# A change to a kernel

A Trainium2 kernel in Tile for eight cores. Each change is traced through the code before it is run; then its result is given, and at the end why.

## The kernel

This version passes the check below. Parts that the changes do not touch are left out, as marked.

~~~python
import numpy as np
import ml_dtypes
from concourse import mybir
F32 = mybir.dt.float32
BF = mybir.dt.bfloat16
ACTF = mybir.ActivationFunctionType
ALU = mybir.AluOpType
AX = mybir.AxisListType
NK = 77
CW = 8 * NK
HB = 4 * NK
PADW = 128 + 2 * NK + 128
EPS = 1e-5
TBL_LN_EXP = 6
TBL_SILU = 18
TBL_COST = 1300.0
TBL_WAIT = 600.0
WINDOW = 80.0
def input_shard_spec():
    b = ("core_a", "core_b")
    return {"x": (b, "hbm", None), "ctx_768": (b, None, None)}
class Thread:
    def __init__(self, gen, prio, t):
        self.gen, self.prio, self.t, self.req = gen, prio, t, None
        self.pend = t
class Planner:
    def __init__(self, slots):
        self.free = {"PE": 0.0, "ACT": 0.0, "DVE": 0.0, "POOL": 0.0, "SP": 0.0}
        self.slots = dict(slots)
        self.events = {}
        self.threads = []
        self.cur = None
        self.table = TBL_LN_EXP
        self.on_table = None
    def add(self, gen, prio, t=0.0):
        self.threads.append(Thread(gen, prio, t))
    def fire(self, name):
        self.events[name] = max(self.cur.t, self.cur.pend)
    def rel(self, tag):
        self.slots[tag] += 1
    def step(self, th):
        self.cur = th
        try:
            th.req = next(th.gen)
        except StopIteration:
            self.threads.remove(th)
    def start_of(self, th):
        r = th.req
        if r[0] == "op":
            t = max(th.t, self.free[r[1]])
            if r[1] == "ACT" and r[4] and r[4] != self.table:
                t = max(t, th.t + TBL_WAIT) + TBL_COST
            return t
        if r[0] == "fill":
            if len(self.threads) == 1:
                return 0.0
            if self.slots["tp"] < 1:
                return None
            return self.free[r[1]] + (r[3] if self.free[r[1]] else 0.0)
        if r[0] == "acq":
            return th.t if self.slots[r[1]] > 0 else None
        if r[0] == "ev":
            return max(th.t, self.events[r[1]]) if r[1] in self.events else None
        if r[0] == "join":
            return max(th.t, th.pend)
        raise ValueError(r)
    def run(self):
        for th in list(self.threads):
            self.step(th)
        now = 0.0
        while self.threads:
            best, cand = None, []
            for th in self.threads:
                s = self.start_of(th)
                if s is not None:
                    cand.append((s, th.prio, th))
            assert cand, [(t.prio, t.req) for t in self.threads]
            best = min(cand, key=lambda c: c[:2])
            eng = best[2].req[1] if best[2].req[0] == "op" else None
            if eng:
                near = [c for c in cand if c[2].req[0] == "op" and c[2].req[1] == eng and c[0] <= best[0] + WINDOW]
                best = min(near, key=lambda c: (c[1], c[0]))
            s, _, th = best
            r = th.req
            now = max(now, s)
            if r[0] == "op":
                if r[1] == "ACT" and r[4] and r[4] != self.table:
# ... lines 88 to 90 left out
                if r[5]:
                    th.pend = max(th.pend, s + r[2] + r[3])
                else:
                    th.t = s + r[2] + r[3]
            elif r[0] == "fill":
# ... lines 96 to 98 left out
            elif r[0] == "acq":
                self.slots[r[1]] -= 1
                th.t = max(s, now)
            else:
                th.t = s
            self.step(th)
def pe(cols, n=1, a=False):
    return ("op", "PE", n * max(25.0, cols * 0.53), 200.0, None, a)
def act(n, psum=True, tbl=None, a=False):
    return ("op", "ACT", (n + (61 if psum else 112)) / 1.2, 170.0, tbl, a)
def dve(n, mode=1, ptr=0, a=False):
    return ("op", "DVE", n / 0.96 / mode + 68 + 59 * ptr, 140.0, None, a)
def pool(n, a=False):
    return ("op", "POOL", 90 + n * 1.85, 150.0, None, a)
def acq(tag):
    return ("acq", tag)
def ev(name):
    return ("ev", name)
JOIN = ("join",)
def kernel(tc, ins, outs):
    nc = tc.nc
    V, S, G, T = nc.vector, nc.scalar, nc.gpsimd, nc.tensor
    out = outs[0]
    bfn = ml_dtypes.bfloat16
    ident_np = np.eye(128, dtype=np.float32)
    sel_np = np.zeros((128, CW), np.float32)
    for h in range(8):
        sel_np[h, h * NK : (h + 1) * NK] = 1.0
    cf_np = np.zeros((128, 136), np.float32)
    cf_np[:, 0:128] = ident_np
    for p in range(128):
        cf_np[p, 128 + p // 16] = 1.0
    hone_np = np.zeros((128, 5, 8), np.float32)
    for j in range(5):
        for p in range(128):
            if j * 128 + p < CW:
                hone_np[p, j, (j * 128 + p) // NK] = 1.0
    ident_d = nc.inline_tensor(ident_np.astype(bfn), name="c_ident")
    cf_d = nc.inline_tensor(cf_np, name="c_f")
    sel_d = nc.inline_tensor(sel_np.astype(bfn), name="c_sel")
    hone_d = nc.inline_tensor(hone_np.astype(bfn), name="c_hone")
    wscr = nc.dram_tensor("w_scr", [2, 8, 256], BF)
    def nosync(later, earlier, why):
        tc.add_manual_dep(
            later.ins,
            earlier.ins.name,
            mybir.DependencyInfo(mybir.DependencyClass.NoSync, mybir.DependencyReason.DATA),
            reason=why,
        )
    def load_table(set_id):
        i = S.add_instruction(
            mybir.InstLoadActFuncSet(
                name=nc.get_next_instruction_name(),
                engine=mybir.EngineType.Activation,
                ins=[],
                outs=[],
                act_func_set_id=set_id,
            )
        )
        return i
    def tab(i):
        return i
    PL = Planner({"sc": 2, "tp": 2, "o": 2, "a2": 4, "sg": 3, "e": 3, "eT": 3, "y": 2, "q": 2, "xn": 3})
    PL.on_table = load_table
    with (
        tc.sbuf_pool(name="w", bufs=1) as P,
        tc.sbuf_pool(name="wk", bufs=2) as W,
        tc.psum_pool(name="ps", bufs=1) as PS,
    ):
        _n = [0]
        def sb(shape, dt, name, tag=None):
            if tag:
                return P.tile(shape, dt, name=name, tag=tag, bufs=1)
            return P.tile(shape, dt, name=name)
        def wk(shape, dt, tag, bufs=2):
            _n[0] += 1
            return W.tile(shape, dt, name=f"{tag}_{_n[0]}", tag=tag, bufs=bufs)
        def psum(tag, bufs, shape, dt):
            _n[0] += 1
            return PS.tile(shape, dt, name=f"{tag}_{_n[0]}", tag=tag, bufs=bufs)
        def sc_t():
            return psum("sc", 2, [128, 2, 512], F32)
        def tp_t(shape, dt):
            return psum("tp", 2, shape, dt)
        def o_t(shape):
            return psum("o", 2, shape, F32)
        kbd = sb([128, 2, 8, NK], BF, "kbd")
        vo = sb([128, 2, 5, 256], BF, "vo")
        def load(eng, shape, dt, name, src, dst=None):
            t = sb(shape, dt, name)
            eng.dma_start(out=t[:], in_=src)
            return t
        def rows(nm, p):
            return ins[nm][:].rearrange("(k p) n -> p k n", p=p)
        SP, GP, AC = nc.sync, nc.gpsimd, nc.scalar
        x = load(SP, [128, 4, 256], BF, "x", ins["x"][0].rearrange("(p i) d -> p i d", i=4))
        ctx = load(SP, [NK, 192], BF, "ctx", ins["ctx_768"][0])
        ident = load(AC, [128, 128], BF, "ident", ident_d[:])
        wkk = sb([96, 2, 1024], BF, "wkk")
        wkk_dma = AC.dma_start(out=wkk[:], in_=rows("L0_xattn_Wk", 96))
        wqT = sb([128, 8, 256], BF, "wqT")
        SP.dma_start_transpose(out=wqT[:], in_=ins["L0_xattn_Wq"][:])
        nosync(load_table(TBL_LN_EXP), wkk_dma, "loads first")
        junk_in = sb([128, 512], BF, "junk_in")
        V.memset(junk_in[:], 0.0)
        G.memset(kbd[:], 0.0)
        wv = load(SP, [96, 2, 1024], BF, "wv", rows("L0_xattn_Wv", 96))
        wo = load(SP, [128, 8, 256], BF, "wo", rows("L0_xattn_Wo", 128))
        vbd = sb([128, 8, PADW], BF, "vbd")
        G.memset(vbd[:], 0.0)
        sel = load(GP, [128, CW], BF, "sel", sel_d[:])
        G.memset(vo[96:128, :, 4, :], 0.0)
        vbd1 = sb([128, 2, 640], BF, "vbd1")
        G.memset(vbd1[:], 0.0)
        nc.gpsimd.dma_start(out=vo[104:105, 1, 4, :], in_=ins["L0_xattn_bo"][:].unsqueeze(0))
        gw = load(GP, [8, 256], BF, "gw", ins["L0_ffn_gate_w"][:])
        cf = load(GP, [128, 136], F32, "cf", cf_d[:])
        identf, hmask = cf[:, 0:128], cf[:, 128:136]
        ws1T = sb([128, 2, 768], BF, "ws1T")
        SP.dma_start_transpose(out=ws1T[:], in_=ins["L0_ffn_Ws1"][:])
        ws2T = sb([128, 3, 256], BF, "ws2T")
        SP.dma_start_transpose(out=ws2T[:], in_=ins["L0_ffn_Ws2"][:])
        w1T = sb([128, 2, 2, 1536], BF, "w1T", "w1T_gath")
        def load_w1(e):
            for yg in range(2):
                SP.dma_start_transpose(
                    out=w1T[:, :, yg, e * 192 : (e + 1) * 192],
                    in_=ins["L0_ffn_W1"][e, yg * 192 : (yg + 1) * 192, :],
                )
        for e in range(3):
            load_w1(e)
        w2 = sb([128, 2, 8, 192], BF, "w2")
        for k in range(2):
            SP.dma_start(
                out=w2[:, k], in_=ins["L0_ffn_W2"][:, k * 128 : (k + 1) * 128, :].rearrange("e p h -> p e h")
            )
        wk1 = load(SP, [96, 2, 256], BF, "wk1", rows("L1_xattn_Wk", 96))
        wv1 = load(SP, [96, 2, 256], BF, "wv1", rows("L1_xattn_Wv", 96))
        bv = load(SP, [128, 2], BF, "bv", ins["L1_xattn_bv"][:].rearrange("(k p) -> p k", p=128))
        wf = load(SP, [128, 2, 256], BF, "wf", rows("L1_ffn_weight", 128))
        brow = {}
        def load_row(nm):
            brow[nm] = load(SP, [128, 256], BF, "b_" + nm, ins[nm][:].partition_broadcast(128))
        load_row("L1_xattn_bk")
        hone = load(SP, [128, 5, 8], BF, "hone", hone_d[:])
        wq1 = load(SP, [128, 2, 256], BF, "wq1", rows("L1_xattn_Wq", 128))
        bqc = load(SP, [128, 2], BF, "bqc", ins["L1_xattn_bq"][:].rearrange("(k p) -> p k", p=128))
        wo1 = load(SP, [128, 2, 256], BF, "wo1", rows("L1_xattn_Wo", 128))
        for nm in ("L1_xattn_bq", "L1_xattn_bo", "L1_xattn_ln_gamma", "L1_xattn_ln_beta", "L1_ffn_bias"):
            load_row(nm)
        for e in range(3, 6):
            load_w1(e)
        w2T = sb([128, 12, 256], BF, "w2T")
        for k in range(2):
            SP.dma_start_transpose(
                out=w2T[:, :, k * 128 : (k + 1) * 128], in_=w2[:, k].rearrange("p e h -> p (e h)")
            )
        for e in range(6, 8):
            load_w1(e)
        eps_t = sb([128, 1], F32, "eps_t")
        V.memset(eps_t[:], EPS)
        ones_f = sb([1, 128], F32, "ones_f")
        V.memset(ones_f[:], 1.0)
        NEN = 3
        en_buf = [sb([128, 640], BF, f"en{i}") for i in range(2 * NEN)]
        for q_, t in enumerate(en_buf):
            V.memset(t[:, CW:640], 0.0)
            if q_ % 2:
                V.memset(t[:, CW : CW + 1], 1.0)
        NMT = 6
        mt_n = [0]
        mt_buf = [sb([128, 128], BF, f"mTb{i}") for i in range(NMT)]
        for t in mt_buf:
            V.memset(t[:], 0.0)
        xnT = sb([128, 2, 512], BF, "xnT")
        ctxT = sb([96, 2, NK], BF, "ctxT")
        m0 = sb([128, 2, 2, CW], BF, "m0")
        x1 = sb([128, 4, 256], F32, "x1")
        xn1T = sb([128, 2, 512], BF, "xn1T")
        gwT = sb([128, 2, 8], BF, "gwT")
        x2 = sb([128, 4, 256], F32, "x2")
        x3 = sb([128, 4, 256], F32, "x3")
        z = sb([128, 4, 256], F32, "z")
        am = sb([128, 4], F32, "am")
        xn2T = sb([128, 2, 512], BF, "xn2T")
        qT = sb([128, 2, 512], BF, "qT")
        zT = sb([128, 2, 512], F32, "zT")
        az = sb([128, 2, 512], F32, "az")
        wTh = [sb([8, 256], BF, f"wTh{h}") for h in range(2)]
        wb = [sb([128, 12, 256], BF, f"wb{h}") for h in range(2)]
        kbd1 = sb([128, 2, 8, NK], BF, "kbd1")
        vb1 = sb([128, 2, 5, 8, 17], BF, "vb1")
        wfT = sb([128, 2, 256], BF, "wfT")
        wscl = sb([128, 2], F32, "wscl")
        def rstd(src, bias=True, cost=1):
            l = wk([128, 1], F32, "lnv", 6)
            r = wk([128, 1], F32, "rstd", 8)
            yield act(1, False, TBL_LN_EXP)
            if bias:
                tab(S.activation(l[:], src, ACTF.Ln, bias=eps_t[:]))
            else:
                tab(S.activation(l[:], src, ACTF.Ln))
            yield act(1, False, TBL_LN_EXP)
            tab(S.activation(r[:], l[:], ACTF.Exp, scale=-0.5))
            return r
        def ln_stats(src):
            st = wk([128, 6], F32, "st", 6)
            mv = wk([128, 2], F32, "mv", 8)
            yield dve(256)
            V.bn_stats(st[:], src)
            yield dve(8)
            V.bn_aggr(mv[:], st[:])
            r = yield from rstd(mv[:, 1:2])
            return mv, r
        def ln_to_T(src, dstT, i, eng="ACT"):
            mv, r = yield from ln_stats(src)
            yield acq("xn")
            xn = wk([128, 256], BF, "xn", 3)
            yield dve(256, 2, 2)
            V.tensor_scalar(xn[:], src, mv[:, 0:1], r[:], ALU.subtract, ALU.mult)
            yield from transpose_pair(xn, dstT, i, eng)
        def transpose_pair(xn, dstT, i, eng="ACT"):
            yield acq("tp")
            yield pe(128, 2)
            tp = tp_t([128, 2, 128], BF)
            for k in range(2):
                T.transpose(tp[:, k], xn[:, k * 128 : (k + 1) * 128], ident[:])
            PL.rel("xn")
            d = dstT[:, :, i * 128 : (i + 1) * 128]
            if eng == "ACT":
                yield act(256)
                S.copy(d, tp[:])
            else:
                yield dve(256)
                V.tensor_copy(d, tp[:])
            PL.rel("tp")
        def pre_ctx():
            yield ("op", "SP", 0.0, 2300.0, None, False)
            yield acq("tp")
            yield pe(128, 2)
            tp = tp_t([96, 2, NK + 1], BF)
            for k in range(2):
                T.transpose(tp[:, k, :NK], ctx[:, k * 96 : (k + 1) * 96], ident[:NK, :NK])
            yield dve(154)
            V.tensor_copy(ctxT[:], tp[:, :, :NK])
            PL.rel("tp")
            PL.fire("ctxT")
        def pre_kv(w_, is_v, t0):
            yield ("op", "SP", 0.0, t0, None, False)
            yield ev("ctxT")
            for b_ in range(2):
# ... lines 350 to 352 left out
                for q_ in range(4):
                    p = b_ * 4 + q_
                    for k in range(2):
                        T.matmul(
                            kp[:, q_ * NK : (q_ + 1) * NK],
                            w_[:, k, p * 128 : (p + 1) * 128],
                            ctxT[:, k],
                            start=k == 0,
                            stop=k == 1,
                        )
                for hh in range(2):
                    src = kp[hh * 64 : hh * 64 + 64, :].rearrange("p (a c) -> p a c", c=NK)
                    sl = slice(b_ * 4, b_ * 4 + 4)
                    if is_v:
                        d = vbd[hh * 64 : hh * 64 + 64, sl, 128 + hh * NK : 128 + (hh + 1) * NK]
                        yield act(HB)
                        S.copy(d, src)
                    else:
                        d = kbd[hh * 64 : hh * 64 + 64, hh, sl, :]
                        if hh:
                            yield act(HB, a=True)
                            S.mul(d, src, 0.125)
                        else:
                            yield dve(HB, a=True)
                            V.tensor_scalar(d, src, 0.125, None, ALU.mult)
                yield JOIN
                PL.rel("o")
                PL.fire(f"vbd{b_}" if is_v else f"kbd{b_}")
        def pre_m(c, f):
            yield ("op", "SP", 0.0, 5000.0, None, False)
# ... lines 383 to 386 left out
            for q_ in range(4):
                p = c * 4 + q_
                T.matmul(
                    mp[:, q_ // 2, (q_ % 2) * 154 : (q_ % 2 + 1) * 154],
                    wqT[:, p, f * 128 : (f + 1) * 128],
                    kbd[:, :, p],
                    start=True,
# ... lines 394 to 396 left out
            if f:
                yield act(CW)
                S.copy(d, mp[:, :, 0:HB])
            else:
                yield dve(CW)
                V.tensor_copy(d, mp[:, :, 0:HB])
            PL.rel("sc")
            PL.fire(f"m{c}{f}")
        def pre_vo(c):
            yield ev(f"vbd{c}")
            for j0 in (0, 2, 4):
                gl = []
                for j in range(j0, min(j0 + 2, 5)):
                    r0 = j * 128
                    rn = min(128, CW - r0)
                    gl.append((j, r0, rn, [g for g in range(4) if g * 154 < r0 + rn and (g + 1) * 154 > r0]))
                yield acq("o")
                yield pe(256, sum(len(g[3]) for g in gl))
                vp = o_t([128, 2, 256])
                for q_, (j, r0, rn, gs) in enumerate(gl):
                    for n, g in enumerate(gs):
                        lo = r0 - 154 * g + 128
                        T.matmul(
                            vp[:rn, q_],
                            vbd[:, c * 4 + g, lo : lo + rn],
                            wo[:, c * 4 + g],
                            start=n == 0,
                            stop=n == len(gs) - 1,
                        )
                if j0 < 4:
                    yield act(512)
                    S.copy(vo[:, c, j0 : j0 + 2], vp[:])
                else:
                    yield act(256)
                    S.copy(vo[:104, c, 4], vp[:104, 0])
                PL.rel("o")
            PL.fire(f"vo{c}")
        def pre_x(i):
            yield ("op", "SP", 0.0, 2300.0, None, False)
            yield from ln_to_T(x[:, i], xnT, i)
            PL.fire(f"xn{i}")
        def pre_gate():
            yield ("op", "SP", 0.0, 15000.0, None, False)
            yield acq("tp")
            yield pe(64, 2)
            tp = tp_t([128, 2, 8], BF)
            for k in range(2):
                T.transpose(tp[:, k], gw[:, k * 128 : (k + 1) * 128], ident[:8, :8])
            yield dve(16)
            V.tensor_copy(gwT[:], tp[:])
            PL.rel("tp")
            PL.fire("gwT")
        def max_and_exp(bt, dst, scale=None):
            nm = wk([128, 8], BF, "nm", 6)
            yield dve(CW)
            V.tensor_reduce(
                nm[:].rearrange("p (b h) -> p b h", b=2),
                bt[:, :, 0:HB].rearrange("p b (h k) -> p b h k", k=NK),
                AX.X,
                ALU.max,
                negate=True,
            )
# ... lines 459 to 477 left out
            yield act(CW, True, TBL_LN_EXP)
            d = dst.rearrange("p (b n) -> p b n", b=2)
            if scale is None:
                tab(S.activation(d, bt[:, :, 0:HB], ACTF.Exp))
            else:
                tab(S.activation(d, bt[:, :, 0:HB], ACTF.Exp, scale=scale))
            PL.rel("sc")
        def to_eT(en):
            yield acq("tp")
            yield pe(128, 5)
            tp = tp_t([128, 5, 128], BF)
            for j in range(5):
                T.transpose(tp[:, j], en[:, j * 128 : (j + 1) * 128], ident[:])
            yield acq("eT")
            eT = wk([128, 5, 128], BF, "eT", 3)
            yield act(640)
            S.copy(eT[:], tp[:])
            PL.rel("tp")
            return eT
        NP = 4
        def attn0_chunk(i, c, o):
# ... lines 499 to 527 left out
            yield pool(NP * NK, a=True)
            G.tensor_tensor(n3[:, 8 - NP :], e3[:, 8 - NP :], rb[:, 8 - NP :], ALU.mult)
            yield dve((8 - NP) * NK, a=True)
            V.tensor_tensor(n3[:, 0 : 8 - NP], e3[:, 0 : 8 - NP], rb[:, 0 : 8 - NP], ALU.mult)
            yield JOIN
            PL.rel("e")
            eT = yield from to_eT(en)
            yield ev(f"vo{c}")
            if c == 0:
                yield acq("o")
                o[0] = o_t([128, 256])
            else:
                yield ev(f"o0_{i}")
            yield pe(256, 5)
# ... lines 542 to 545 left out
        def attn0_tail(i, o):
            yield ev(f"o1_{i}")
            yield dve(256)
            V.tensor_tensor(x1[:, i], o[0][:], x[:, i], ALU.add)
            PL.rel("o")
            yield from ln_to_T(x1[:, i], xn1T, i)
            PL.fire(f"xn1_{i}")
        def router(h):
# ... lines 554 to 568 left out
            for q_ in range(2):
                yield dve(8)
                V.max(top[:, q_], lg[:, q_])
            ls = wk([128, 2, 8], F32, "ls")
            yield dve(16)
            V.tensor_tensor(ls[:], lg[:], top[:, :, 0:1].broadcast_to([128, 2, 8]), ALU.subtract)
            le = wk([128, 2, 8], F32, "le")
            yield act(16, False, TBL_LN_EXP)
# ... lines 577 to 586 left out
            yield dve(16)
            V.tensor_tensor(kp[:], kp[:], le[:], ALU.mult)
            wd = wk([128, 2, 8], BF, "wd")
            yield dve(16)
            V.tensor_tensor(wd[:], kp[:], rs[:].unsqueeze(2).broadcast_to([128, 2, 8]), ALU.mult)
            yield acq("tp")
            yield pe(128, 2)
# ... lines 594 to 599 left out
            yield ("op", "SP", 2200.0, 0.0, None, False)
            nc.sync.dma_start(out=wscr[h], in_=wTh[h][:])
            yield ("op", "SP", 1800.0, 2500.0, None, False)
            for lo, t0, par in ((0, 0, 0), (0, 1, 0), (64, 0, 0), (64, 1, 1), (0, 2, 1), (64, 2, 1)):
                if t0 != 1:
                    if lo:
                        continue
                    nc.sync.dma_start(
                        out=wb[h][:, t0::3, :], in_=wscr[h][par::2].unsqueeze(0).broadcast_to([128, 4, 256])
                    )
                else:
                    nc.sync.dma_start(
                        out=wb[h][lo : lo + 64, 1::3, :],
                        in_=wscr[h][par::2].unsqueeze(0).broadcast_to([64, 4, 256]),
# ... lines 614 to 616 left out
        def ffn_w1(t, k, yg):
            if t < 3:
                c0 = yg * 384 + t * 128
                return ws1T[:, k, c0 : c0 + 128]
            u = t - 3
            return w1T[:, k, yg, u * 128 : (u + 1) * 128]
        def ffn_group(h, gi, acc):
            g = groups[gi]
# ... lines 625 to 645 left out
            yield dve(256 * n)
            V.tensor_tensor(a2[:, 0 : 256 * n], hp[:, 0, 0 : 256 * n], sg[:, 0 : 256 * n], ALU.mult)
            PL.rel("sc")
            PL.rel("sg")
            ex = [q_ for q_, t in enumerate(g) if t >= 3]
            if ex:
# ... lines 652 to 655 left out
                V.tensor_tensor(
                    a2[:, c0:c1],
                    a2[:, c0:c1],
                    wb[h][:, t0 : t0 + len(ex), :].rearrange("p a b -> p (a b)"),
                    ALU.mult,
                )
            if gi == 0:
                yield acq("o")
                acc[0] = o_t([128, 2, 256])
                V.memset(acc[0][:], 0.0)
            else:
                yield ev(f"acc{h}_{gi-1}")
            yield pe(256, 2 * n)
            for q_, t in enumerate(g):
                w2s = ws2T[:, t] if t < 3 else w2T[:, t - 3]
                for i in range(2):
                    T.matmul(
# ... lines 673 to 681 left out
        def ffn_tail(h, acc):
            yield ev(f"acc{h}_7")
            for q_ in range(2):
                i = 2 * h + q_
                yield dve(256)
                V.tensor_tensor(x2[:, i], acc[0][:, q_], x1[:, i], ALU.add)
                PL.fire(f"x2_{i}")
            PL.rel("o")
        def pre1():
# ... lines 691 to 718 left out
            PL.rel("o")
            yield dve(2)
            V.tensor_copy(bqf[:], bqc[:])
            hm_b = hmask.unsqueeze(2).broadcast_to([128, 8, NK])
            for f in range(2):
                yield pool(CW)
                G.tensor_tensor(
                    vbd1[:, f, 0:CW].rearrange("p (h k) -> p h k", k=NK),
                    vt1s[:, f].unsqueeze(1).broadcast_to([128, 8, NK]),
                    hm_b,
                    ALU.mult,
                )
            ksq = wk([NK, 256], F32, "ksq", 1)
            kss = wk([NK, 1], F32, "kss", 1)
            yield act(256, False)
            S.activation(ksq[:], k1[:], ACTF.Square, accum_out=kss[:])
            yield dve(1)
            V.tensor_scalar(kss[:], kss[:], 1e-24, None, ALU.max)
            kl = wk([NK, 1], F32, "kl", 1)
            yield act(1, False, TBL_LN_EXP)
            tab(S.activation(kl[:], kss[:], ACTF.Ln))
            kr = wk([NK, 1], F32, "kr", 1)
            yield act(1, False, TBL_LN_EXP)
            tab(S.activation(kr[:], kl[:], ACTF.Exp, scale=-0.5))
            k1n = wk([NK, 256], BF, "k1n", 1)
            yield dve(256, 2, 1)
            V.tensor_scalar(k1n[:], k1[:], kr[:], None, ALU.mult)
            yield acq("tp")
            yield pe(128, 2)
            kt = tp_t([128, 2, NK + 1], BF)
            for f in range(2):
                T.transpose(kt[:, f, :NK], k1n[:, f * 128 : (f + 1) * 128], ident[:NK, :NK])
            k1T = wk([128, 2, NK + 1], F32, "k1T", 1)
            yield dve(154)
            V.tensor_copy(k1T[:, :, 0:NK], kt[:, :, 0:NK])
            PL.rel("tp")
            for f in range(2):
                yield pool(CW)
                G.tensor_tensor(
                    kbd1[:, f], k1T[:, f, 0:NK].unsqueeze(1).broadcast_to([128, 8, NK]), hm_b, ALU.mult
                )
            for f in range(2):
                for j0, nj in ((0, 4), (4, 1)):
                    yield acq("o")
                    yield pe(128, nj)
                    vp = o_t([128, 4, 128])
                    for j in range(nj):
                        T.matmul(
                            vp[:, j],
                            vbd1[:, f, (j0 + j) * 128 : (j0 + j + 1) * 128],
                            ident[:],
                            start=True,
                            stop=True,
                        )
                    yield act(nj * 128)
                    S.copy(
                        vb1[:, f, j0 : j0 + nj, :, 0:16], vp[:, 0:nj].rearrange("p j (h d) -> p j h d", d=16)
                    )
                    PL.rel("o")
                yield pool(40)
                G.tensor_copy(vb1[:, f, :, :, 16], hone[:])
            PL.fire("pre1")
        def scale_chain(src, tag):
            t_ = wk([128, 1], F32, tag + "t", 1)
            V.tensor_reduce(t_[:], src, AX.X, ALU.max)
            V.tensor_scalar(t_[:], t_[:], 1e-12, None, ALU.max)
            V.reciprocal(t_[:], t_[:])
            s_ = wk([128, 1], F32, tag + "s", 1)
            V.tensor_scalar(s_[:], t_[:], 448.0, 448.0, ALU.mult, ALU.min)
            i_ = wk([128, 1], F32, tag + "i", 1)
            V.reciprocal(i_[:], s_[:])
            return s_, i_
        def quant(dst, src, asrc, s_, shape, tag):
            t_ = wk(shape, F32, tag + "t", 2)
            V.tensor_scalar(t_[:], asrc, s_[:], 1.5 * 2.0**14, ALU.mult, ALU.max)
            w_ = wk(shape, F32, tag + "w", 2)
            V.scalar_tensor_tensor(w_[:], src, s_[:], t_[:], ALU.mult, ALU.add)
            V.tensor_tensor(w_[:], w_[:], t_[:], ALU.subtract)
            V.tensor_scalar(dst, w_[:], 448.0, -448.0, ALU.min, ALU.max)
        wq_state = {}
        def pre_w():
            yield ("op", "SP", 0.0, 24000.0, None, False)
            wabs = wk([128, 1], F32, "wabs", 1)
            yield dve(512)
            V.tensor_reduce(wabs[:], wf[:], AX.XY, ALU.max, apply_absolute_value=True)
            yield acq("tp")
            yield pe(512)
            tp = tp_t([1, 128], F32)
            T.transpose(tp[:], wabs[:], identf)
            row = wk([1, 1], F32, "wrow", 1)
            yield dve(128)
            V.tensor_reduce(row[:], tp[:], AX.X, ALU.max)
            PL.rel("tp")
            yield acq("tp")
            yield pe(25)
            bc = tp_t([128, 1], F32)
            T.matmul(bc[:], ones_f[:], row[:], start=True, stop=True)
            yield dve(1, a=True)
            s_, i_ = scale_chain(bc[:], "ws")
            PL.rel("tp")
            wq_state["i"] = i_
            awf = wk([128, 2, 256], F32, "awf", 1)
            yield act(512, False)
            S.activation(awf[:], wf[:], ACTF.Abs, scale=2.0**20)
            wqz = wk([128, 2, 256], BF, "wqz", 1)
            yield dve(2000)
            quant(wqz[:], wf[:], awf[:], s_, [128, 2, 256], "qw")
            yield acq("tp")
            yield pe(128, 4)
            tp = tp_t([128, 2, 2, 128], BF)
            for o_ in range(2):
                for k in range(2):
                    T.transpose(tp[:, k, o_], wqz[:, o_, k * 128 : (k + 1) * 128], ident[:])
            yield act(512)
            S.copy(wfT[:].rearrange("p k (o c) -> p k o c", o=2), tp[:])
            PL.rel("tp")
            PL.fire("wfT")
        st1 = [dict() for _ in range(4)]
        def l1_head(i):
            yield ev(f"x2_{i}")
            st = st1[i]
            st["x2b"] = x2b = wk([128, 256], F32, "x2b", 4)
            yield pool(256, a=True)
            G.tensor_tensor(x2b[:], x2[:, i], brow["L1_xattn_ln_beta"][:], ALU.add)
            yield from ln_to_T(x2[:, i], xn2T, i)
            PL.fire(f"xn2_{i}")
            yield acq("tp")
            yield pe(128, 4)
            qp = tp_t([128, 2, 128], F32)
            for f in range(2):
                for k in range(2):
                    T.matmul(
                        qp[:, f],
                        wq1[:, k, f * 128 : (f + 1) * 128],
                        xn2T[:, k, i * 128 : (i + 1) * 128],
                        start=k == 0,
                        stop=k == 1,
                    )
            yield act(256)
            for f in range(2):
                S.activation(qT[:, f, i * 128 : (i + 1) * 128], qp[:, f], ACTF.Identity, bias=bqf[:, f : f + 1])
            PL.rel("tp")
            PL.fire(f"qT_{i}")
        def l1_q(i):
            yield ev(f"xn2_{i}")
            st = st1[i]
            yield acq("o")
            yield pe(256, 2)
            qp = o_t([128, 256])
            for k in range(2):
                T.matmul(qp[:], xn2T[:, k, i * 128 : (i + 1) * 128], wq1[:, k], start=k == 0, stop=k == 1)
            yield acq("q")
            q = wk([128, 256], F32, "q", 2)
            yield dve(256)
            V.tensor_tensor(q[:], qp[:], brow["L1_xattn_bq"][:], ALU.add)
            PL.rel("o")
            qsq = wk([128, 256], F32, "qsq", 1)
            qss = wk([128, 1], F32, "qss", 4)
            yield act(256, False)
            S.activation(qsq[:], q[:], ACTF.Square, accum_out=qss[:])
            yield dve(1)
            V.tensor_scalar(qss[:], qss[:], 1e-24, 16.0, ALU.max, ALU.mult)
            st["qr"] = yield from rstd(qss[:], bias=False)
            PL.fire(f"qr_{i}")
# ... lines 883 to 887 left out
        def l1_chunk(i, f, o):
# ... lines 889 to 907 left out
            if f == 0:
                yield acq("o")
                o[0] = o_t([128, 16, 17])
            else:
                yield ev(f"p0_{i}")
            yield pe(51, 5)
            for j in range(5):
                h0 = j * 128 // NK
                h1 = min(j * 128 + 127, CW - 1) // NK + 1
                T.matmul(
                    o[0][:, f * 8 + h0 : f * 8 + h1, :],
# ... lines 919 to 926 left out
        def l1_tail(i, o):
# ... lines 928 to 933 left out
            yield dve(256)
            V.tensor_tensor(on[:], o[0][:, :, 0:16], rs[:].unsqueeze(2).broadcast_to([128, 16, 16]), ALU.mult)
            PL.rel("o")
            yield acq("tp")
# ... lines 938 to 958 left out
            yield dve(256, 2, 2)
            V.tensor_scalar(y[:], y[:], mv[:, 0:1], r[:], ALU.subtract, ALU.mult)
            eng, ee = (G, pool) if i < 3 else (V, dve)
            yield ee(256)
            eng.tensor_tensor(y[:], y[:], brow["L1_xattn_ln_gamma"][:], ALU.mult)
            yield ee(256)
            eng.tensor_tensor(x3[:, i], y[:], st["x2b"][:], ALU.add)
            PL.rel("y")
            mv, r = yield from ln_stats(x3[:, i])
            yield dve(256, 2, 2)
            V.tensor_scalar(z[:, i], x3[:, i], mv[:, 0:1], r[:], ALU.subtract, ALU.mult)
            yield dve(256)
            V.tensor_reduce(am[:, i : i + 1], z[:, i], AX.X, ALU.max, apply_absolute_value=True)
            PL.fire(f"am_{i}")
            if i < 3:
                yield from z_T(i)
        def z_T(i):
# ... lines 976 to 978 left out
            for k in range(2):
                T.transpose(tp[:, k], z[:, i, k * 128 : (k + 1) * 128], identf)
            sl = slice(i * 128, (i + 1) * 128)
            yield act(256, a=True)
            S.activation(az[:, :, sl], tp[:], ACTF.Abs, scale=2.0**20)
            yield act(256, a=True)
            S.copy(zT[:, :, sl], tp[:])
            yield JOIN
            PL.rel("tp")
            G_ = brow["L1_ffn_bias"]
            yield pool(256)
            G.tensor_tensor(x3[:, i], x3[:, i], G_[:], ALU.add)
        bqf = sb([128, 2], F32, "bqf")
        def junk_mm(cols):
            junk = tp_t([128, cols], F32)
            T.matmul(junk[:], junk_in[:, 0:128], junk_in[:, 0:cols], start=True, stop=True)
        def warm(n):
            for _ in range(n):
                yield pe(512 * 1.5)
                junk_mm(512)
            PL.cur.t = 0.0
        def filler(gap):
            while True:
                yield ("fill", "PE", 384 * 0.53, gap)
                junk_mm(384)
        PL.add(warm(8), -1)
        PL.add(filler(90.0), 10**6)
        PL.add(pre_ctx(), 0)
        PL.add(pre_kv(wkk, False, 3500.0), 1)
        for i in range(4):
            PL.add(pre_x(i), 5 + i)
        for c in range(2):
            for f in range(2):
                PL.add(pre_m(c, f), 2)
        PL.add(pre_kv(wv, True, 5500.0), 20)
        for c in range(2):
            PL.add(pre_vo(c), 150 + c)
        PL.add(pre_gate(), 300)
        os_ = [[None] for _ in range(4)]
        for i in range(4):
            for c in range(2):
                PL.add(attn0_chunk(i, c, os_[i]), 100 + 10 * i + c)
            PL.add(attn0_tail(i, os_[i]), 50 + i)
        accs = [[None], [None]]
        for h in range(2):
            PL.add(router(h), 60 + h)
            for gi in range(8):
                PL.add(ffn_group(h, gi, accs[h]), 500 + 100 * h + gi)
            PL.add(ffn_tail(h, accs[h]), 500 + 100 * h)
        PL.add(pre1(), 460)
        PL.add(pre_w(), 470)
        o1_ = [[None] for _ in range(4)]
        for i in range(4):
            PL.add(l1_head(i), 720 + i)
            PL.add(l1_q(i), 730 + i)
            for f in range(2):
                PL.add(l1_chunk(i, f, o1_[i]), 800 + 10 * i + f)
            PL.add(l1_tail(i, o1_[i]), 700 + i)
        engs = mybir.EngineType
        with tc.manual_schedule(engines={engs.PE, engs.Activation, engs.DVE, engs.Pool, engs.SP}):
            PL.run()
        am1 = wk([128, 1], F32, "am1", 1)
        V.tensor_reduce(am1[:], am[:], AX.X, ALU.max)
        tp = tp_t([1, 128], F32)
        T.transpose(tp[:], am1[:], identf)
        mine = sb([1, 1], F32, "mine")
        V.tensor_reduce(mine[:], tp[:], AX.X, ALU.max)
        every = sb([1, 8, 1], F32, "every")
        V.tensor_copy(every[:, :, 0], am[0:1, 2:3].broadcast_to([1, 8]))
        with tc.collective(replica_groups=[list(range(8))], shared_outs=[every[:]], sems=1) as cc:
            (recv,) = cc.sems
            inc = cc.remote_dma_broadcast_einops(every[:], mine[:], remote_sem=recv, repeat="R p f -> S p R f")
            cc.wait_inc(recv, inc, acquire=[every[:]])
        def drive(gen):
            for _ in gen:
                pass
        PL.cur = Thread(None, 0, 0)
        drive(z_T(3))
        bc = tp_t([128, 8], F32)
        T.matmul(bc[:], ones_f[:], every[:].rearrange("p r f -> p (r f)"), start=True, stop=True)
        s_, i_ = scale_chain(bc[:], "xs")
        comb = wk([128, 1], F32, "comb", 1)
        V.tensor_tensor(comb[:], i_[:], wq_state["i"][:], ALU.mult)
        zq = sb([128, 2, 512], BF, "zq")
        res = sb([128, 4, 256], BF, "res")
        for h in range(2):
            sl = slice(h * 256, (h + 1) * 256)
            quant(zq[:, :, sl], zT[:, :, sl], az[:, :, sl], s_, [128, 2, 256], "qw")
            for i in (2 * h, 2 * h + 1):
                fo = o_t([128, 256])
                for k in range(2):
                    T.matmul(fo[:], zq[:, k, i * 128 : (i + 1) * 128], wfT[:, k], start=k == 0, stop=k == 1)
                V.scalar_tensor_tensor(res[:, i], fo[:], comb[:], x3[:, i], ALU.mult, ALU.add)
        gath = sb([128, 8, 1024], BF, "gath", "w1T_gath")
        V.tensor_copy(gath[0:1, :, 0:1], every[:])
        with tc.collective(replica_groups=[list(range(8))], shared_outs=[gath[:]], sems=1) as cc:
            (recv,) = cc.sems
            inc = cc.remote_dma_broadcast_einops(
                gath[:], res[:].rearrange("p i d -> p (i d)"), remote_sem=recv, repeat="R p f -> S p R f"
            )
            cc.wait_inc(recv, inc, acquire=[gath[:]])
        for r in range(8):
            nc.sync.dma_start(
                out=out[r // 2, (r % 2) * 512 : (r % 2 + 1) * 512, :].rearrange("(p i) d -> p (i d)", i=4),
                in_=gath[:, r],
            )
~~~

## The check

Each version is built for the chip and then run in the instruction-level simulator with its race detector on. The run must end, and the outputs must be finite and agree with the reference within bounds. A version can fail by a data race, a semaphore race, a deadlock, NaN or inf, wrong values, a read of memory that it has not written, or a refusal by the build. The simulator fills memory that was never written with NaN and refuses most reads of bytes that still belong to an earlier tile. Tile gives a tile its slot at its first write; tiles of one tag take their slots in the order in which the code first writes them, while other ready work may be reordered; a deadlock over slots is found when the kernel is built. The race detector takes semaphore waits and drains, with what follows from them, as order. Queue order serves between TensorE's matmuls and transposes, except in the row-tile case below; on another engine it does not order a compute instruction's write after an earlier compute instruction's read, whatever the distance. It also counts as data races, when nothing orders them, two engines on one PSUM bank and 32-partition quadrant, reads included; two matmuls from different row tiles of one tiling mode into one bank and quadrant; and two Pool instructions in which different Q7 cores both read or both write the same 16 partitions, the cores being counted from each operand's start partition. A wait on an engine's compute instruction covers its earlier compute instructions. Most reads of SBUF or PSUM bytes last written under another tensor's name are refused, padding included.

## Change 1, to the kernel above

~~~diff
--- before.py
+++ after.py
@@ -184,8 +184,8 @@
             return psum("o", 2, shape, F32)
         kbd = sb([128, 2, 8, NK], BF, "kbd")
         vo = sb([128, 2, 5, 256], BF, "vo")
-        def load(eng, shape, dt, name, src, dst=None):
-            t = sb(shape, dt, name)
+        def load(eng, shape, dt, name, src, tag=None):
+            t = sb(shape, dt, name, tag)
             eng.dma_start(out=t[:], in_=src)
             return t
         def rows(nm, p):
@@ -194,16 +194,16 @@
         x = load(SP, [128, 4, 256], BF, "x", ins["x"][0].rearrange("(p i) d -> p i d", i=4))
         ctx = load(SP, [NK, 192], BF, "ctx", ins["ctx_768"][0])
         ident = load(AC, [128, 128], BF, "ident", ident_d[:])
-        wkk = sb([96, 2, 1024], BF, "wkk")
+        wkk = sb([96, 2, 1024], BF, "wkk", "g0")
         wkk_dma = AC.dma_start(out=wkk[:], in_=rows("L0_xattn_Wk", 96))
-        wqT = sb([128, 8, 256], BF, "wqT")
+        wqT = sb([128, 8, 256], BF, "wqT", "g1")
         SP.dma_start_transpose(out=wqT[:], in_=ins["L0_xattn_Wq"][:])
         nosync(load_table(TBL_LN_EXP), wkk_dma, "loads first")
         junk_in = sb([128, 512], BF, "junk_in")
         V.memset(junk_in[:], 0.0)
         G.memset(kbd[:], 0.0)
-        wv = load(SP, [96, 2, 1024], BF, "wv", rows("L0_xattn_Wv", 96))
-        wo = load(SP, [128, 8, 256], BF, "wo", rows("L0_xattn_Wo", 128))
+        wv = load(SP, [96, 2, 1024], BF, "wv", rows("L0_xattn_Wv", 96), "g2")
+        wo = load(SP, [128, 8, 256], BF, "wo", rows("L0_xattn_Wo", 128), "g3")
         vbd = sb([128, 8, PADW], BF, "vbd")
         G.memset(vbd[:], 0.0)
         sel = load(GP, [128, CW], BF, "sel", sel_d[:])
@@ -218,7 +218,7 @@
         SP.dma_start_transpose(out=ws1T[:], in_=ins["L0_ffn_Ws1"][:])
         ws2T = sb([128, 3, 256], BF, "ws2T")
         SP.dma_start_transpose(out=ws2T[:], in_=ins["L0_ffn_Ws2"][:])
-        w1T = sb([128, 2, 2, 1536], BF, "w1T", "w1T_gath")
+        w1T = sb([128, 2, 2, 1536], BF, "w1T")
         def load_w1(e):
             for yg in range(2):
                 SP.dma_start_transpose(
@@ -279,7 +279,8 @@
         x2 = sb([128, 4, 256], F32, "x2")
         x3 = sb([128, 4, 256], F32, "x3")
         z = sb([128, 4, 256], F32, "z")
-        am = sb([128, 4], F32, "am")
+        am = sb([128, 5], F32, "am")
+        V.memset(am[:, 4:5], 1e-12)
         xn2T = sb([128, 2, 512], BF, "xn2T")
         qT = sb([128, 2, 512], BF, "qT")
         zT = sb([128, 2, 512], F32, "zT")
@@ -781,7 +782,6 @@
         def scale_chain(src, tag):
             t_ = wk([128, 1], F32, tag + "t", 1)
             V.tensor_reduce(t_[:], src, AX.X, ALU.max)
-            V.tensor_scalar(t_[:], t_[:], 1e-12, None, ALU.max)
             V.reciprocal(t_[:], t_[:])
             s_ = wk([128, 1], F32, tag + "s", 1)
             V.tensor_scalar(s_[:], t_[:], 448.0, 448.0, ALU.mult, ALU.min)
@@ -808,6 +808,7 @@
             row = wk([1, 1], F32, "wrow", 1)
             yield dve(128)
             V.tensor_reduce(row[:], tp[:], AX.X, ALU.max)
+            V.tensor_scalar(row[:], row[:], 1e-12, None, ALU.max)
             PL.rel("tp")
             yield acq("tp")
             yield pe(25)
@@ -1057,28 +1058,55 @@
         bc = tp_t([128, 8], F32)
         T.matmul(bc[:], ones_f[:], every[:].rearrange("p r f -> p (r f)"), start=True, stop=True)
         s_, i_ = scale_chain(bc[:], "xs")
-        comb = wk([128, 1], F32, "comb", 1)
-        V.tensor_tensor(comb[:], i_[:], wq_state["i"][:], ALU.mult)
-        zq = sb([128, 2, 512], BF, "zq")
-        res = sb([128, 4, 256], BF, "res")
-        for h in range(2):
-            sl = slice(h * 256, (h + 1) * 256)
-            quant(zq[:, :, sl], zT[:, :, sl], az[:, :, sl], s_, [128, 2, 256], "qw")
-            for i in (2 * h, 2 * h + 1):
+        ncomb = wk([128, 1], F32, "ncomb", 1)
+        V.scalar_tensor_tensor(ncomb[:], i_[:], -1.0, wq_state["i"][:], ALU.mult, ALU.mult)
+        MIN_T = 1.5 * 2.0**14
+        gath, gsrc = [], []
+        for i in range(4):
+            gath.append(sb([128, 8, 256], BF, f"gath{i}", f"g{i}"))
+            gsrc.append(sb([128, 256], BF, f"res{i}"))
+            V.tensor_copy(gath[i][0:1, :, 0:1], every[:])
+        uv = []
+        for i in range(1, 4):
+            sl = slice(i * 128, (i + 1) * 128)
+            u_ = wk([128, 2, 128], F32, "uq", 3)
+            v_ = wk([128, 2, 128], F32, "vq", 3)
+            S.mul(u_[:], az[:, :, sl], s_[:])
+            S.mul(v_[:], zT[:, :, sl], s_[:])
+            uv.append((u_, v_))
+        with tc.collective(replica_groups=[list(range(8))], shared_outs=[g[:] for g in gath], sems=4) as cc:
+            for i in range(4):
+                sl = slice(i * 128, (i + 1) * 128)
+                w_ = wk([128, 2, 128], F32, "ww", 2)
+                zq = wk([128, 2, 128], BF, "zq", 2)
+                if i == 0:
+                    u_ = wk([128, 2, 128], F32, "uq0", 1)
+                    V.tensor_scalar(u_[:], az[:, :, sl], s_[:], MIN_T, ALU.mult, ALU.max)
+                    V.scalar_tensor_tensor(w_[:], zT[:, :, sl], s_[:], u_[:], ALU.mult, ALU.add)
+                    V.tensor_tensor(w_[:], u_[:], w_[:], ALU.subtract)
+                else:
+                    u_, v_ = uv[i - 1]
+                    V.scalar_tensor_tensor(w_[:], u_[:], MIN_T, v_[:], ALU.max, ALU.add)
+                    V.scalar_tensor_tensor(w_[:], u_[:], MIN_T, w_[:], ALU.max, ALU.subtract)
+                V.tensor_scalar(zq[:], w_[:], 448.0, -448.0, ALU.min, ALU.max)
                 fo = o_t([128, 256])
                 for k in range(2):
-                    T.matmul(fo[:], zq[:, k, i * 128 : (i + 1) * 128], wfT[:, k], start=k == 0, stop=k == 1)
-                V.scalar_tensor_tensor(res[:, i], fo[:], comb[:], x3[:, i], ALU.mult, ALU.add)
-        gath = sb([128, 8, 1024], BF, "gath", "w1T_gath")
-        V.tensor_copy(gath[0:1, :, 0:1], every[:])
-        with tc.collective(replica_groups=[list(range(8))], shared_outs=[gath[:]], sems=1) as cc:
-            (recv,) = cc.sems
-            inc = cc.remote_dma_broadcast_einops(
-                gath[:], res[:].rearrange("p i d -> p (i d)"), remote_sem=recv, repeat="R p f -> S p R f"
-            )
-            cc.wait_inc(recv, inc, acquire=[gath[:]])
-        for r in range(8):
-            nc.sync.dma_start(
-                out=out[r // 2, (r % 2) * 512 : (r % 2 + 1) * 512, :].rearrange("(p i) d -> p (i d)", i=4),
-                in_=gath[:, r],
-            )
+                    T.matmul(fo[:], zq[:, k], wfT[:, k], start=k == 0, stop=k == 1)
+                if i < 3:
+                    yb = wk([128, 256], F32, "yb", 2)
+                    S.mul(yb[:], fo[:], ncomb[:])
+                    G.tensor_tensor(gsrc[i][:], yb[:], x3[:, i], ALU.add)
+                else:
+                    V.scalar_tensor_tensor(gsrc[i][:], fo[:], ncomb[:], x3[:, i], ALU.mult, ALU.add)
+            incs = []
+            for i in range(4):
+                incs.append(
+                    cc.remote_dma_broadcast_einops(
+                        gath[i][:], gsrc[i][:], remote_sem=cc.sems[i], repeat="R p f -> S p R f"
+                    )
+                )
+            for i in range(4):
+                cc.wait_inc(cc.sems[i], incs[i], acquire=[gath[i][:]])
+        ov = out[:].rearrange("b (h p i) d -> i p (b h) d", h=2, i=4)
+        for i in range(4):
+            nc.sync.dma_start(out=ov[i], in_=gath[i][:])
~~~

### Trace

1. Hunks in order.
 - `load` swaps the unused `dst` for `tag`, which goes to `sb`.
 - `wkk`, `wqT`, `wv`, `wo` get tags g0, g1, g2, g3 (one slot each).
 - `w1T` loses the tag it shared with `gath`.
 - `am` grows to `[128, 5]`, with column 4 set to 1e-12.
 - `scale_chain` loses its 1e-12 clamp; `pre_w` gains one on `row`.
 - The tail is rewritten: `ncomb`, four `gath` tiles on g0..g3, four `res` tiles, quantisation partly on ScalarE with the sign flipped, one collective with four semaphores, four output DMAs.

2. `load` callers. Only `wv` and `wo` pass a seventh argument ("g2", "g3"), and no printed call uses `dst=`. With no tag, `sb` takes its `P.tile(shape, dt, name=name)` branch as before. Closed.

3. Slot sizes and lives for g0..g3. `wkk` and `wv` are 2·1024·2 = 4096 B per partition, `wqT` and `wo` are 8·256·2 = 4096 B, and `gath[i]` is 8·256·2 = 4096 B, so no tag grows. Each has `bufs=1`. Could the second tile of a tag be stuck? `gath[i]` gets its slot at `V.tensor_copy(gath[i][0:1, :, 0:1], every[:])`. The printed readers of the old tiles are `pre_kv(wkk...)`, `pre_m` with `wqT`, `pre_kv(wv...)` and `pre_vo` with `wo`, all traced within `PL.run()`. The copies come later, after `every` has been received, so no earlier consumer depends on them. No cycle appears. Some lines of `pre_kv` and `pre_m` are left out; they too run inside `PL.run()`.

4. Can a peer's broadcast land on a slot still holding weights? The tensor_copy is the first write of the new tile and must follow the release of the old one, which depends on all its accessors. It stands before `with tc.collective(... shared_outs=[g[:] for g in gath], sems=4)`, so all four tiles are claimed before they are shared, as the removed `gath` was. Partitions 96 to 127 of g0 and g2, where the weights had only 96 rows, belong to the new tile and are filled by the broadcast before being read. The copy is `[1, 8, 1]` to `[1, 8, 1]`, fp32 to bf16 in SBUF, which is legal.

5. `am`. `V.memset(am[:, 4:5], 1e-12)` writes column 4; each `l1_tail` writes `am[:, i : i + 1]` for i = 0..3. `V.tensor_reduce(am1[:], am[:], AX.X, ALU.max)` now reads five written columns. Hence `mine` ≥ 1e-12 on each core, and the largest of the eight is at least that. Removing the clamp from "xs" leaves the reciprocal finite. In "ws", `row` is clamped before `T.matmul(bc[:], ones_f[:], row[:]...)`, so `bc` carries the same floor. The clamp reads what the preceding VectorE reduce writes, and the DRAIN after every DVE op does not make that safe according to the Trainium skill's VectorE page; Tile tracks the dependency on `row` and inserts the wait. Closed.

6. Signs. Before, w = z·s + t, then w − t, and fo·comb + x3. Now, for i = 0: u = max(az·s, 24576), w = z·s + u, then `V.tensor_tensor(w_[:], u_[:], w_[:], ALU.subtract)` gives u − w, the negated quantised value. For i = 1..3: max(u, 24576) + v, then max(u, 24576) − w, also negated. The clamp ±448 is symmetric. `ncomb` = (i_ · −1)·wi. Two negations cancel: fo·ncomb + x3 equals the former result.

7. Does moving the products to ScalarE change rounding? `S.mul(u_[:], az[:, :, sl], s_[:])` and the same for v are single fp32 products written to fp32 tiles; the VectorE version rounded its product in fp32 too. The large-constant rounding still happens in an fp32 add, and the subtraction of nearby values keeps it. A `[128, 1]` scale is a legal ScalarE operand; the ScalarE page allows scale as a per-partition pointer. Copy and identity are in every table set, so no load is missing.

8. Slots of the new work tags. "uq" and "vq" have 3 buffers and 3 tiles each, all first written before the collective. "uq0": one. "ww" and "zq" have 2 buffers and 4 tiles: trip 0 takes slot 0, trip 1 slot 1, trip 2 slot 0 after the `tensor_scalar` into `zq` of trip 0 has read it, trip 3 slot 1. `zq` trip 2 follows the two matmuls of trip 0. `yb` has three tiles on two slots; the third follows the Pool add of trip 0. `fo` uses tag "o" with two banks; trip 2 follows the ScalarE read of trip 0. Every reader that frees a slot is traced before the next claimant. No cycle over slots in these lines.

9. Could the collective block change this, since compute is now traced inside it? If such a body were one unit that admits no slot turnover, trips 2 and 3 would stall. Nothing printed says so, and the Trainium skill does not say. The ready signals need the `gath` copies, traced before, not the compute. This remains a residual risk.

10. PSUM engines. `fo` is `[128, 256]` F32, 1 KiB in its own bank. For trips 0 to 2 PE writes then ScalarE reads; trip 3 PE writes then `V.scalar_tensor_tensor(gsrc[i][:], fo[:], ncomb[:], x3[:, i]...)` reads, one PSUM tensor input. Each reader depends on the matmuls; the other bank is a separate tile. Pool reads only `yb` and `x3`, both SBUF, never PSUM.

11. Pool adds. All operands start at partition 0, so the same Q7 core serves the same 16 partitions in each. `x3[:, i]` was written by the Pool bias add of `z_T`; for i = 3 `drive(z_T(3))` adds the bias before VectorE reads it. `z_T`'s omitted head is not needed here. `zT` and `az` for block 3 are also written there, before the ScalarE products.

12. Broadcasts. `gsrc[i]` is `[128, 256]`, repeated to `[128, 8, 256]`. Four transfers increment four separate `cc.sems[i]`, and each wait uses its own `incs[i]`; one transfer's partial counts cannot satisfy another's wait. Sources are fully written on Pool or VectorE before the DMA by tile dependency, and never rewritten.

13. Output. `"b (h p i) d -> i p (b h) d"` with h=2, i=4 gives p=128. Row = 512h + 4p + i. Block r = 2b + h, so r=0 is b 0, rows 0..511; r=3 is b 1, rows 512..1023; r=7 is b 3, the upper half. The removed loop used `r // 2` and `(r % 2) * 512` with `(p i)`, the same mapping. b stride 1024·256 is twice the h stride, so the merge is legal. Partition is the leading SBUF dimension. Each read follows `acquire=[gath[i][:]]`.

14. Space. The old w1T_gath slot was 16384 B, now 12288. `zq` and `res` removed: 4096. Added: res tiles 2048, uq and vq 6144, ww 2048, zq 1024, uq0 1024, yb 2048, that is 14336. Net +6144 B. The persistent tiles of pool `w` come to about 146 000 B; the work pool cannot be fully added since shapes are left out.

15. Weighing. No printed line gives a fault. The riskiest new access is the remote write into slots formerly holding weights, closed by the `V.tensor_copy(gath[i][0:1, :, 0:1], every[:])` ahead of the collective. What remains is compute inside the collective body. The forecast is a pass.

Verdict before the run: it passes the check (chance of passing: 77 in 100).

### Result

The version passed the check.

## Why change 1 passed

A near version deadlocked:

~~~text
concourse.bass_interp.DeadlockException: Deadlock detected!
Tile uq_506_1928 (needed by I-1929, InstTensorScalarPtr from kernel.py::1084) is waiting for a slot of tag 'uq' of pool 'wk' (bufs=3); all of that tag's slots are held by uq_498_1912, uq_500_1916, uq_502_1920.
If the tiles on a line above must be live at the same time, raise bufs= for their tag or give some of them another tag.
Core 0, ins I-1930, InstTensorScalarPtr from kernel.py::1085 deadlocked waiting for instruction I-1929, InstTensorScalarPtr from kernel.py::1084 to complete in instruction I-1930
[cut]
~~~

From that version to this one:

~~~diff
--- before.py
+++ after.py
@@ -1081,5 +1081,5 @@
                 zq = wk([128, 2, 128], BF, "zq", 2)
                 if i == 0:
-                    u_ = wk([128, 2, 128], F32, "uq", 3)
+                    u_ = wk([128, 2, 128], F32, "uq0", 1)
                     V.tensor_scalar(u_[:], az[:, :, sl], s_[:], MIN_T, ALU.mult, ALU.max)
                     V.scalar_tensor_tensor(w_[:], zT[:, :, sl], s_[:], u_[:], ALU.mult, ALU.add)
~~~

The easiest break is over slots of tag "uq". The loop `for i in range(1, 4):` writes three `u_` tiles with `wk([128, 2, 128], F32, "uq", 3)`, which takes all three slots before the collective body starts. Each is read last by `V.scalar_tensor_tensor(w_[:], u_[:], MIN_T, w_[:], ALU.max, ALU.subtract)` in trips 1 to 3.

Trip 0 needs a further tile. Here it is `wk([128, 2, 128], F32, "uq0", 1)`, a tag with its own slot, so trip 0 waits for none of those readers.

The near version wrote `wk([128, 2, 128], F32, "uq", 3)` there. Its message names the fourth tile, `uq_506_1928`, waiting for a slot while `uq_498_1912`, `uq_500_1916` and `uq_502_1920` hold all three. I-1930, trip 0's `V.scalar_tensor_tensor`, waits for I-1929, the `V.tensor_scalar` that needs the slot.

Trips 1 to 3 likely could not go ahead and free one. I-1930 is the first write of trip 0's `w_`, tag "ww", and tiles of one tag are first written in code order, so trip 1's `w_` must follow it. That order comes from the stated rule on tags; the message prints only the slot wait and I-1930 behind I-1929. Tile found the cycle while building, so no program reached a chip.

The trace in hindsight. One detail is false: step 2 calls the tag passed for `wv` and `wo` a seventh argument, but it is the sixth; nothing rests on that count. The steps on slots hold. Step 8 decided it: "uq" has three tiles on three slots and trip 0 uses "uq0". It did not say that sharing "uq" would close a cycle through "ww", which the near version shows.

Step 14 recounts: 14336 B added, 4096 B freed by `zq` and `res`, 4096 B by the split of the shared tag, net 6144 B; the persistent tiles come to about 146 000 B.

Step 9 left compute inside the collective body open, and the pass settles that this version builds and runs so in the simulator. Step 14 gave no total for the work pool; the build found the space. Steps 3 and 11 touch left-out lines of `pre_kv`, `pre_m` and `z_T` without resting on a guess about them. Step 7's rounding was judged, and the check accepted the values.

To carry over. When tiles are written ahead of the loop that consumes them, count every claimant of their tag, including a special first trip, against `bufs`; if that trip comes before the readers that free a slot and they must follow it, as here through "ww", a tag of its own or one more buffer cures it.
